# A change to a kernel

A Trainium2 kernel in Tile for eight cores. Each change is traced through the code before it is run; then its result is given, and at the end why.

## The inputs

From the reference program:

~~~python
kernel_name = 'mk_adaln_d1_jaxref_r8_700f6c'
~~~

The reference program's inputs, by name, type and shape, before any split over the cores:

~~~text
L0_attn_hidden_states: bfloat16 [4, 1024, 128]
L0_attn_Wqkv: bfloat16 [384, 128]
L0_attn_bqkv: bfloat16 [384]
L0_attn_Wd: bfloat16 [128, 128]
L0_attn_bd: bfloat16 [128]
L0_ffn_Wq: bfloat16 [512, 128]
L0_ffn_keys: bfloat16 [4, 128, 2, 64]
L0_ffn_down_embed: bfloat16 [2048, 128]
L0_ffn_up_embed: bfloat16 [2048, 128]
L0_ffn_Wg: bfloat16 [512, 128]
L0_ffn_Wu: bfloat16 [512, 128]
L0_ffn_Wd: bfloat16 [128, 512]
L0_c: bfloat16 [4, 128]
L0_wmod: bfloat16 [128, 768]
~~~

## The kernel

This version passes the check below. Parts that the changes do not touch are left out, as marked.

~~~python
import math
import numpy as np
import ml_dtypes
import concourse.bass as bass
import concourse.tile as tile
from concourse import mybir
from concourse.kernels.custom_comms.mesh import tile_mesh_allgather_device, tile_mesh_alltoall_device
BF = mybir.dt.bfloat16
F32 = mybir.dt.float32
U32 = mybir.dt.uint32
Alu = mybir.AluOpType
Act = mybir.ActivationFunctionType
AX = mybir.AxisListType
GRP = [list(range(8))]
NF = 15
def input_shard_spec():
    return {}
def _consts():
    cols = {}
    parts = []
    pos = 0
    def put(name, arr):
        nonlocal pos
        a = np.zeros((128, arr.shape[1]), np.float32)
        a[: arr.shape[0]] = arr
        cols[name] = (pos, arr.shape[1])
        parts.append(a)
        pos += arr.shape[1]
# ... lines 29 to 32 left out
    put("iota", np.tile(np.arange(128, dtype=np.float32)[None], (128, 1)))
# ... lines 34 to 39 left out
    for hh in range(4):
# ... lines 41 to 46 left out
    put("neg", np.tile(np.where(np.arange(32)[None] < loc[:, None], 0.0, -1e30), (1, 8)))
    put("cmask", np.where(np.arange(128)[None] > np.arange(128)[:, None], -1e30, 0.0))
    t = np.arange(1024, dtype=np.float32)
    C, S = np.cos(t), np.sin(t)
    Tq = np.zeros((128, 1024))
    Tk = np.zeros((128, 1024))
    sc = 8.0 ** -0.5
    for hh in range(4):
# ... lines 55 to 72 left out
    cb = np.concatenate(parts, 1)
# ... lines 74 to 87 left out
def kernel(tc, ins, outs):
# ... lines 89 to 91 left out
    cb_np, CC, arr_np = _consts()
    NCB = cb_np.shape[1]
    cbd = nc.inline_tensor(cb_np, name="cbtab")
# ... lines 95 to 98 left out
    cur = [None]
    clk = {"T": 0.0, "V": 0.0, "A": 0.0, "G": 0.0, "-": 0.0}
    def cost(e, op, a, k):
# ... lines 102 to 107 left out
        if e == "T":
            q = a[1].shape[0] <= 32
            return max(0.012, n / 4800) if q else max(0.025, n / 1200)
        if e == "A":
            return 0.06 + n / 1200
        if e == "G":
            return 0.1 + n / 500
        return 0.06 + n / (1700 if n > 600 else 960)
    class Px:
        def __init__(self, eng, e):
            self.eng, self.e = eng, e
        def __getattr__(self, op):
            f, e = getattr(self.eng, op), self.e
            def call(*a, **k):
                if cur[0] is None:
                    return f(*a, **k)
                cur[0].pend.append((e, cost(e, op, a, k), lambda: f(*a, **k)))
            return call
    V, A, G_, T_ = Px(nc.vector, "V"), Px(nc.scalar, "A"), Px(nc.gpsimd, "G"), Px(nc.tensor, "T")
    def defer(fn, wait=0.0):
        if cur[0] is None:
            fn()
        else:
            cur[0].pend.append(("-", wait, fn))
    def mm(o, l, r, start=True, stop=True, **k):
        return T_.matmul(o, l, r, start=start, stop=stop, skip_group_check=True, **k)
    sp_cm = tc.sbuf_pool(name="main", bufs=1)
    sp = sp_cm.__enter__()
    cb = sp.tile([128, NCB], BF, name="cb")
    arr = sp.tile([128, 576], BF, name="arr")
    wqkv = sp.tile([128, 3, 128], BF, name="wqkv")
    bqkv = sp.tile([128, 3], BF, name="bqkv")
    wmod = sp.tile([128, 768], BF, name="wmod")
    call = sp.tile([4, 128], BF, name="call")
    cown = sp.tile([128, 1], BF, name="cown")
    xres = sp.tile([128, 4, 128], BF, name="xres")
    wd_n = sp.tile([128, 128], BF, name="wd_n")
    bd = sp.tile([1, 128], BF, name="bd")
    rla = tc.sbuf_pool(name="rolla", bufs=2)
    ra = rla.__enter__()
    rl = tc.sbuf_pool(name="roll", bufs=2)
    rp = rl.__enter__()
    x_sb = rp.tile([128, 8, 128], BF, name="x_sb", tag="SW")
    xn = rp.tile([128, 8, 128], BF, name="xn", tag="SW")
    down_n = rp.tile([128, 16, 128], BF, name="down_n", tag="Q", bufs=1)
    stg = rp.tile([128, 32, 128], BF, name="stg", tag="Y", bufs=1)
    wq_n, keys_n, wg_n, wu_n, wdf_n = (stg[:, 4 * k : 4 * k + 4, :] for k in range(5))
    up_n = sp.tile([128, 16, 128], BF, name="up_n")
    def C(name, rows=128, a=0, n=None):
        p, w = CC[name]
        return cb[0:rows, p + a : p + a + (w if n is None else n)]
    c0 = CC["Tq"][0]
# ... lines 160 to 166 left out
    nc.scalar.dma_start(out=cb[:, c0:NCB], in_=cbd[:, c0:NCB])
# ... lines 168 to 181 left out
    ident = C("ident")
    iota = C("iota")
    hT = sp.tile([128, 1024], BF, name="hT")
    QF = [sp.tile([128, 1024], BF, name=f"QF{g}") for g in range(2)]
    KF = [sp.tile([128, 1024], BF, name=f"KF{g}") for g in range(2)]
    AV = [sp.tile([128, 64], BF, name=f"AV{i}") for i in range(8)]
    Ep = sp.tile([128, 4, 8, 2, 32], BF, name="Ep")
    dInit = sp.tile([128, 8, 72], BF, name="dInit")
    ones = sp.tile([128, 1], BF, name="ones")
    nc.vector.memset(ones[:], 1.0)
    ones1 = sp.tile([1, 128], BF, name="ones1")
    nc.vector.memset(ones1[:], 1.0)
    nhalf = sp.tile([128, 8], F32, name="nhalf")
    nc.gpsimd.memset(nhalf[:], -0.5)
    send = [sp.tile([64, 8, 32], BF, name=f"send{t}") for t in range(4)]
    recv = [sp.tile([64, 8, 32], BF, name=f"recv{t}") for t in range(4)]
    modv = sp.tile([128, 2], F32, name="modv")
    MOD = sp.tile([128, 512], F32, name="MOD")
    wdT = sp.tile([64, 2, 128], BF, name="wdT")
    BIAS = sp.tile([128, 128], F32, name="BIAS")
    fl3 = lambda t: t.rearrange("p a b -> p (a b)")
    def silu_small(dst, src, shape, tagn):
        th = sp.tile(shape, F32, name="th" + tagn)
        A.activation(th[:], src, Act.Tanh, scale=0.5)
        V.tensor_scalar(th[:], th[:], 1.0, 0.5, Alu.add, Alu.mult)
        V.tensor_tensor(dst, th[:], src, Alu.mult)
    pcm = tc.psum_pool(name="ps", bufs=1)
    pp = pcm.__enter__()
    state = {"lanes": False, "mutex": set()}
    free = ["w"]
    flags = set()
    def S4(nm="S"):
        return pp.tile([128, 4, 512], F32, name=nm, tag="S")
    def TF(nm="TF", shape=(128, 8, 64), dt=F32):
        return pp.tile(list(shape), dt, name=nm, tag="TF")
    def TU(nm="TU", shape=(128, 8, 32), dt=F32):
        return pp.tile(list(shape), dt, name=nm, tag="TU")
    def RAt(nm="RA", shape=(128, 128), dt=F32):
        return pp.tile(list(shape), dt, name=nm, tag="RA")
    def Wt(nm="w", shape=(128, 512), dt=F32, tag=None):
        if tag is None:
            tag = "w"
            if state["lanes"]:
                tag = free.pop(0)
                state["pb"] = tag
        return pp.tile(list(shape), dt, name=nm, tag=tag)
    def rel(b):
        defer(lambda: free.append(b))
    def relp():
        if "pb" in state:
            rel(state.pop("pb"))
    scown = sp.tile([128, 1], BF, name="scown")
    st = sp.tile([128, 8, 6], F32, name="st")
    mv = sp.tile([128, 8, 2], F32, name="mv")
    rstd = sp.tile([128, 8], F32, name="rstd")
    WA = sp.tile([128, 576], BF, name="WA")
    BA = sp.tile([128, 4], F32, name="BA")
    prod = sp.tile([128, 2, 512], BF, name="prod")
    dE = sp.tile([128, 8, 8], F32, name="dE")
    Vs = sp.tile([128, 64, 8], F32, name="Vs")
    gate = {}
    sqs = []
    def stats(c):
        ns = range(c * 4, c * 4 + 4)
        for n in ns:
            nc.vector.bn_stats(st[:, n, :], x_sb[:, n, :])
        for n in ns:
            nc.vector.bn_aggr(mv[:, n, :], st[:, n, :])
        r = slice(c * 4, c * 4 + 4)
        nc.vector.tensor_scalar(rstd[:, r], mv[:, r, 1], 1e-5, None, Alu.add)
        gate["pool"] = nc.gpsimd.tensor_tensor(rstd[:, r], rstd[:, r], nhalf[:, r], Alu.pow)
# ... lines 253 to 271 left out
    def lnorm(c):
        tp = (TF, TU)[c]("tp", (128, 512), BF)
        for n in range(c * 4, c * 4 + 4):
            gate["dve"] = nc.vector.tensor_scalar(xn[:, n, :], x_sb[:, n, :], mv[:, n, 0:1], rstd[:, n : n + 1], Alu.subtract, Alu.mult)
            gate["pe"] = nc.tensor.transpose(tp[:, (n % 4) * 128 : (n % 4) * 128 + 128], xn[:, n, :], ident)
        gate["act"] = nc.scalar.activation(hT[:, c * 512 : c * 512 + 512], tp[:], Act.Identity, bias=modv[:, 0:1], scale=modv[:, 1:2])
    def feats(c):
        cs = slice(c * 512, c * 512 + 512)
        fps = S4("fp") if c == 0 else None
        alt = (TF, TU, RAt, Wt)
        sq4 = rp.tile([128, 4, 512], BF, name="sq4", tag=("XB", "SW")[c], bufs=1 + c)
        for g in range(2):
            for a, (F, T) in enumerate(((QF, "Tq"), (KF, "Tk"))):
                o = a * 2 + g
                fp = fps[:, o, :] if c == 0 else alt[o]("fp", (128, 512))[:]
                mm(fp, WA[:, o * 128 : o * 128 + 128], hT[:, cs])
                if a == 0:
                    nc.vector.scalar_tensor_tensor(F[g][:, cs], fp, BA[:, o : o + 1], C(T)[:, cs], Alu.add, Alu.mult)
                else:
                    fa = rp.tile([128, 512], BF, name="fa", bufs=3)
                    nc.scalar.activation(fa[:], fp, Act.Identity, bias=BA[:, o : o + 1])
                    nc.vector.tensor_tensor(F[g][:, cs], fa[:], C(T)[:, cs], Alu.mult)
                k = a * 2 + g
                sq = sq4[:, k, :]
                if a == 0:
                    nc.scalar.activation(sq, F[g][:, cs], Act.Square)
                else:
                    nc.vector.tensor_tensor(sq, F[g][:, cs], F[g][:, cs], Alu.mult)
                sqs.append((k, c, sq))
    def diagv(c):
        while not free:
            yield 1
        bk = free.pop(0)
        vp = Wt("vp", (128, 4, 64), tag=bk)
        for n in range(4):
            mm(vp[:, n, :], hT[:, (c * 4 + n) * 128 : (c * 4 + n) * 128 + 128], WA[:, 512:576], start=(n == 0))
        A.copy(fl3(Vs[:, c * 32 : c * 32 + 32, :]), fl3(vp[:]))
        rel(bk)
        yield 1
        while not free:
            yield 1
        bk = free.pop(0)
        dg = Wt("dg", (128, 32), tag=bk)
        for g in range(2):
            cs = slice(c * 512, c * 512 + 512)
            V.tensor_tensor(prod[:, g, :], QF[g][:, cs], KF[g][:, cs], Alu.mult)
            for i in range(4):
                k = i * 128
                mm(dg[:, i * 8 + g : i * 8 + 8 : 2], prod[:, g, k : k + 128], C("bones"), start=(g == 0 and i == 0))
        r = slice(c * 4, c * 4 + 4)
        A.activation(fl3(dE[:, r, :]), dg[:], Act.Exp)
        rel(bk)
        V.tensor_tensor(
            dInit[:, r, 0:64].rearrange("p i (h c) -> p i h c", c=8),
            Vs[:, c * 32 : c * 32 + 32, :].rearrange("p (i h) c -> p i h c", i=4),
            dE[:, r, :].unsqueeze(3).to_broadcast([128, 4, 8, 8]),
            Alu.mult,
        )
        defer(lambda: dvd.add(c))
        yield 1
    def guard():
        nm = sp.tile([128, 2], F32, name="nm")
        np_ = S4("np")
        for k, c, sq in sqs:
            mm(np_[32 * k : 32 * k + 32, c, :], C("nq" if k < 2 else "nk"), sq)
        for c in range(2):
            nc.vector.tensor_reduce(nm[:, c : c + 1], np_[:, c, :], axis=AX.X, op=Alu.max)
        nmb = sp.tile([128, 1], BF, name="nmb")
        nc.vector.tensor_tensor(nmb[:], nm[:, 0:1], nm[:, 1:2], Alu.max)
        row = RAt("nrow")
        mm(row[0:1, :], nmb[:], ident)
        rs = sp.tile([1, 128], F32, name="nrs")
        nc.vector.tensor_copy(rs[:], row[0:1, :])
        pr = sp.tile([1, 64], F32, name="npr")
        nc.vector.tensor_tensor(pr[:], rs[:, 0:64], rs[:, 64:128], Alu.mult)
        pm1 = sp.tile([1, 1], F32, name="npm")
        nc.vector.reduce_max(pm1[:], pr[:], axis=AX.X)
        fl = sp.tile([1, 1], mybir.dt.int32, name="nfl")
        nc.vector.tensor_scalar(fl[:], pm1[:], 1000000.0, None, Alu.min)
        rv = nc.values_load(fl[0:1, 0:1], engines=[mybir.EngineType.PE, mybir.EngineType.DVE], min_val=0, max_val=1000000)
        with tc.If(rv > 5625):
            mt = [rp.tile([128, 128], BF, name=f"mt{g}", tag="SW") for g in range(2)]
            for g in range(2):
                nc.vector.memset(mt[g][:], 0.0)
            t2 = rp.tile([128, 128], F32, name="gt", tag="XB", bufs=1)
            m2 = sp.tile([128, 2], F32, name="m2")
            for i in range(8):
                qs = slice(i * 128, i * 128 + 128)
                for g in range(2):
                    for hh in range(4):
                        r = slice(32 * hh, 32 * hh + NF)
                        s_ = S4("sg")
                        sv = s_[:, 0:2, :].rearrange("p a b -> p (a b)")
                        n = (i + 1) * 128
                        for a in range(0, n, 512):
                            w = min(512, n - a)
                            mm(sv[:, a : a + w], QF[g][r, qs], KF[g][r, a : a + w])
                        nc.vector.tensor_tensor(t2[:], sv[:, n - 128 : n], C("cmask"), Alu.add)
                        nc.vector.reduce_max(m2[:, 0:1], t2[:], axis=AX.X)
                        if i:
                            nc.vector.reduce_max(m2[:, 1:2], sv[:, 0 : n - 128], axis=AX.X)
                            nc.vector.tensor_tensor(m2[:, 0:1], m2[:, 0:1], m2[:, 1:2], Alu.max)
                        nc.vector.tensor_scalar(mt[g][:, 32 * hh + 14 : 32 * hh + 15], m2[:, 0:1], -1.0, None, Alu.mult)
                    mp = RAt("mp")
                    mm(mp[:], mt[g][:], ident)
                    nc.vector.tensor_tensor(QF[g][:, qs], QF[g][:, qs], mp[:], Alu.add)
    def packed(c):
        ep = S4("ep")
        for hh in range(4):
            mm(ep[:, hh, 0:256], ident, C("neg"))
        for i in range(4):
            for g in range(2):
                for hh in range(4):
                    r = slice(32 * hh, 32 * hh + NF)
                    for s in range(4):
                        sl = slice((c * 4 + i) * 128 + 32 * s, (c * 4 + i) * 128 + 32 * s + 32)
                        o = (i * 2 + g) * 32
                        mm(ep[32 * s : 32 * s + 32, hh, o : o + 32], QF[g][r, sl], KF[g][r, sl], start=False)
        yield 1
        for hp in range(2):
            A.activation(
                Ep[:, hp * 2 : hp * 2 + 2, c * 4 : c * 4 + 4].rearrange("p h b c d -> p h (b c d)"), ep[:, hp * 2 : hp * 2 + 2, 0:256], Act.Exp
            )
        yield 1
        for hp in range(2):
            V.reduce_sum(
                dZ[:, hp * 2 : hp * 2 + 2, c * 4 : c * 4 + 4, :].rearrange("p h i g -> p h (i g)"),
                Ep[:, hp * 2 : hp * 2 + 2, c * 4 : c * 4 + 4].rearrange("p h i g d -> p h (i g) d"),
                axis=AX.X,
            )
        yield 1
        ready.add(c)
    ETs, TPs, done, ready, dvd = {}, {}, set(), set(), set()
    dZ = sp.tile([128, 4, 8, 2], F32, name="dZ")
    def scores(i):
        while i >= 4 and not (("c", i - 4) in flags and ("t", i - 4) in flags):
            yield 1
        ETs[i] = ET = ra.tile([128, i + 1, 8, 128], BF, name=f"ET{i}", tag=f"ET{i % 4}", bufs=1)
        qs = slice(i * 128, i * 128 + 128)
        for j0 in range(0, i + 1, 4):
            nj = min(4, i + 1 - j0)
            for g in range(2):
                s4 = S4("s_")
                for jj in range(nj):
                    for hh in range(4):
                        r = slice(32 * hh, 32 * hh + NF)
                        js = slice((j0 + jj) * 128, (j0 + jj) * 128 + 128)
                        mm(s4[:, hh, jj * 128 : jj * 128 + 128], KF[g][r, js], QF[g][r, qs], start=(jj == 0))
                yield 1
                for hh in range(4):
                    A.activation(
                        ET[:, j0 : j0 + nj, hh * 2 + g, :], s4[:, hh, 0 : nj * 128].rearrange("p (j q) -> p j q", q=128), Act.Exp
                    )
                    if hh == 1 and nj > 2:
                        yield 1
                yield 1
        done.add(i)
    def tphase(i):
        while i not in done or i // 4 not in ready or i // 4 not in dvd:
            yield 1
        ET = ETs[i]
        PT = (TF, TU)[i % 2]
# ... lines 434 to 437 left out
        Z = PT("Z", (128, 8))
# ... lines 439 to 448 left out
        Zi = ra.tile([128, 8], F32, name="Zi", bufs=4)
        V.reciprocal(Zi[:], Z[:])
        F = ra.tile([128, 8, 32], BF, name="F0")
        FT = ra.tile([128, 8, 32], BF, name="FT0")
# ... lines 453 to 460 left out
        FTT = ra.tile([128, 8, 64], BF, name="FTT1")
        V.tensor_tensor(FTT[:, :, 32:64], FT[:], C("eye32").unsqueeze(1).to_broadcast([128, 8, 32]), Alu.add)
        yield 1
        NT, cur = FT, F
        for k in range(1, 6):
# ... lines 466 to 479 left out
            if k == 5:
                TT = ra.tile([128, 8, 32], BF, name="T5", bufs=4)
                V.tensor_tensor(TT[:], pa[:, :, 32:64], FTT[:, :, 32:64], Alu.add)
                break
            new = ra.tile([128, 8, 64], BF, name=f"FTT{k + 1}") if k > 1 else FTT
            nxt = ra.tile([128, 8, 32], BF, name=f"F{k}")
# ... lines 486 to 499 left out
        TPs[i] = TT, Zi
        flags.add(("t", i))
    def chain(i):
        while i not in TPs:
            yield 1
        ET, (TT, Zi) = ETs[i], TPs[i]
        RA = RAt("RA", (128, 256))
        mm(RA[:, 0:64], ident, dInit[:, i, 0:64])
        for j in range(i):
            for h in range(8):
                mm(RA[:, h * 8 : h * 8 + 8], ET[:, j, h, :], AV[j][:, h * 8 : h * 8 + 8], start=False)
        for s in range(4):
            r = slice(32 * s, 32 * s + 32)
            if s:
                for h in range(8):
                    mm(RA[r, h * 8 : h * 8 + 8], ET[0 : 32 * s, i, h, 32 * s : 32 * s + 32], AV[i][0 : 32 * s, h * 8 : h * 8 + 8], start=False)
            R = ra.tile([128, 64], BF, name="R")
            V.tensor_tensor(
                R[r, :].rearrange("p (h c) -> p h c", c=8),
                RA[r, 0:64].rearrange("p (h c) -> p h c", c=8),
                Zi[r, :].unsqueeze(2).to_broadcast([32, 8, 8]),
                Alu.mult,
            )
            yield 1
            for h in range(8):
                mm(RA[r, 64 + h * 8 : 72 + h * 8], TT[r, h, :], R[r, h * 8 : h * 8 + 8], start=(h == 0))
            V.tensor_copy(AV[i][r, :], RA[r, 64:128])
            yield 1
        mm(RA[0:64, 128:256], AV[i][:], ident)
        V.tensor_copy(fl3(send[i // 2][:, (i % 2) * 4 : (i % 2) * 4 + 4, :]), RA[0:64, 128:256])
        if i % 2 == 1:
            defer(lambda: tile_mesh_alltoall_device(tc, recv[i // 2][:], send[i // 2][:], replica_groups=GRP))
            yield 1
            lanes.append(Lane([ffn(i // 2)], clk["V"] + 5.0, 0.3 + 0.1 * (i // 2)))
        yield 1
        flags.add(("c", i))
    def run(g):
        for _ in g:
            pass
    keysT = sp.tile([128, 4, 128], BF, name="keysT")
    downT = sp.tile([128, 16, 128], BF, name="downT")
    wgT = sp.tile([128, 4, 128], BF, name="wgT")
    wuT = sp.tile([128, 4, 128], BF, name="wuT")
    wdfT = sp.tile([128, 4, 128], BF, name="wdfT")
    wdfull = sp.tile([128, 128], BF, name="wdfull")
    Wc = sp.tile([128, 1024], BF, name="Wc")
    bvb = sp.tile([128, 128], BF, name="bvb")
    xb = sp.tile([128, 4, 128], F32, name="xb")
    gaT, sbT, cbT, gbT = (MOD[:, k * 128 : k * 128 + 128] for k in range(4))
    def prep():
        while not free:
            yield 1
        sc4 = sp.tile([4, 128], F32, name="sc4")
        silu_small(sc4[:], call[:], [4, 128], "b")
        sc3 = sp.tile([4, 3, 128], BF, name="sc3")
        scr = sp.tile([4, 128], F32, name="scr")
# ... lines 556 to 563 left out
        scT = sp.tile([128, 3, 4], BF, name="scT")
# ... lines 565 to 569 left out
        mods = sp.tile([4, 768], F32, name="mods")
        for c, (lo, hi) in enumerate(((0, 512), (512, 768))):
            m4 = Wt("m4")
            for n in range(3):
                mm(m4[0:4, 0 : hi - lo], scT[:, n, :], wmod[:, lo:hi], start=(n == 0), stop=(n == 2))
            A.copy(mods[:, lo:hi], m4[0:4, 0 : hi - lo])
            relp()
# ... lines 577 to 579 left out
        mexp = sp.tile([4, 512], F32, name="mexp")
        mabs = sp.tile([4, 128], F32, name="mabs")
        sgn = sp.tile([4, 128], F32, name="sgn")
        for src, dst in ((256, 0), (640, 384)):
# ... lines 584 to 594 left out
        oneB = sp.tile([4, 128], F32, name="oneB")
        G_.tensor_copy(oneB[:], C("oneB", 4))
        me = Wt("me")
        mm(me[:], oneB[:], mexp[:])
        A.copy(MOD[:], me[:])
        relp()
# ... lines 601 to 603 left out
        def tgrp(dst, srcs):
            t1 = Wt("t1", (128, 1024), BF)
            for n, sr in enumerate(srcs):
                T_.transpose(t1[:, n * 128 : n * 128 + 128], sr, ident)
            A.copy(dst, t1[:, 0 : len(srcs) * 128])
        for a in range(4):
            tgrp(fl3(downT[:, a * 4 : a * 4 + 4, :]), [down_n[:, a * 4 + n, :] for n in range(4)])
            relp()
            yield 1
# ... lines 613 to 634 left out
        t1 = Wt("t1", (128, 1024), BF)
        T_.transpose(t1[:, 0:128], wd_n[:], ident)
        T_.transpose(t1[0:64, 128:256], wd_n[:, 0:64], ident)
        T_.transpose(t1[0:64, 256:384], wd_n[:, 64:128], ident)
        A.copy(wdfull[:], t1[:, 0:128])
        A.copy(fl3(wdT[:]), t1[0:64, 128:384])
# ... lines 641 to 644 left out
        for p in range(2):
            wcp = Wt("wcp")
            for h in range(4):
                r = slice(64 * p, 64 * p + 64)
                mm(wcp[:, h * 128 : h * 128 + 128], wq_n[r, h, :], keysT[r, h, :], start=(h == 0))
            A.copy(Wc[:, p * 512 : p * 512 + 512], wcp[:])
            relp()
# ... lines 652 to 665 left out
    with tc.issue_after(gate["pool"].ins):
        iotaY = sp.tile([128, 128, 32], BF, name="iotaY")
        G_.tensor_copy(iotaY[:], iota.unsqueeze(2).to_broadcast([128, 128, 32]))
    def ffn(t):
        W = Wt
        while "prep" not in flags or (t > 1 and ("f", t - 2) not in flags):
            yield 1
        tanh = t < 3
        xo = rp.tile([128, 128], F32, name="xo", bufs=3)
        rc = rp.tile([64, 2, 128], BF, name="rc")
# ... lines 676 to 687 left out
        st2 = rp.tile([128, 6], F32, name="st2")
        mv2 = rp.tile([128, 2], F32, name="mv2")
        rs2 = rp.tile([128, 1], F32, name="rs2")
# ... lines 691 to 695 left out
        hn = rp.tile([128, 128], F32, name="hn")
# ... lines 697 to 699 left out
        hb = rp.tile([128, 128], BF, name="hb")
# ... lines 701 to 708 left out
        h2 = rp.tile([128, 128], BF, name="h2")
# ... lines 710 to 712 left out
        vx = rp.tile([128, 8, 8], F32, name="vx")
        vi = rp.tile([128, 8, 8], U32, name="vi")
        vf = rp.tile([128, 8, 8], F32, name="vf")
        cand = rp.tile([128, 4, 8, 8], F32, name="cand", bufs=1)
        top = rp.tile([128, 4, 8], F32, name="top")
        pk = rp.tile([128, 4, 8], U32, name="pk")
        SW = rp.tile([128, 16, 128], BF, name="SW")
        sgt = rp.tile([128, 512], BF, name="sgt")
# ... lines 721 to 723 left out
        am = rp.tile([128, 4, 128], BF, name="am")
        for p in range(2):
# ... lines 726 to 731 left out
            sims = rp.tile([128, 512], F32, name="sims", bufs=1)
# ... lines 733 to 747 left out
        def gate_up():
            while "C" in state["mutex"]:
                yield 1
            state["mutex"].add("C")
            for a in range(4):
                while not free:
                    yield 1
                bk = free.pop(0)
                w_ = W("w_", tag=bk)
                for n in range(4):
                    mm(w_[:, n * 128 : n * 128 + 128], downT[:, a * 4 + n, :], h2[:], start=(n == 0))
                yield 1
                swv = SW[:, a * 4 : a * 4 + 4, :]
                wv = w_[:].rearrange("p (b t) -> p b t", t=128)
                if tanh:
                    th = rp.tile([128, 4, 128], F32, name="th", bufs=1)
                    th1 = rp.tile([128, 4, 128], BF, name="th1")
                    wc_ = rp.tile([128, 4, 128], BF, name="wc_")
                    A.activation(fl3(th[:]), w_[:], Act.Tanh, scale=0.5)
                    A.copy(fl3(wc_[:]), w_[:])
                    rel(bk)
                    G_.tensor_scalar(th1[:], th[:], 1.0, None, Alu.add)
                    G_.tensor_tensor(swv, th1[:], wc_[:], Alu.mult)
                else:
                    A.activation(swv, wv, Act.Silu)
                    rel(bk)
                yield 1
            while not free:
                yield 1
            bk = free.pop(0)
            mg = W("mg", tag=bk)
            for n in range(4):
                mm(mg[:, n * 128 : n * 128 + 128], wgT[:, n, :], h2[:], start=(n == 0))
            yield 1
            if tanh:
                th = rp.tile([128, 4, 128], F32, name="th", bufs=1)
                th1 = rp.tile([128, 4, 128], BF, name="th1")
                wc_ = rp.tile([128, 4, 128], BF, name="wc_")
                A.activation(fl3(th[:]), mg[:], Act.Tanh, scale=0.5)
                A.copy(fl3(wc_[:]), mg[:])
                rel(bk)
                G_.tensor_scalar(fl3(th1[:]), fl3(th[:]), 1.0, None, Alu.add)
                G_.tensor_tensor(sgt[:], fl3(th1[:]), fl3(wc_[:]), Alu.mult)
            else:
                A.activation(sgt[:], mg[:], Act.Silu)
                rel(bk)
            yield 1
            while not free:
                yield 1
            bk = free.pop(0)
            mu = W("mu", tag=bk)
            for n in range(4):
                mm(mu[:, n * 128 : n * 128 + 128], wuT[:, n, :], h2[:], start=(n == 0))
            yield 1
            V.scalar_tensor_tensor(fl3(am[:]), sgt[:], 0.5 if tanh else 1.0, mu[:], Alu.mult, Alu.mult)
            rel(bk)
            yield 1
            state["mutex"].discard("C")
            fin.add("g")
        def topk():
            while "B" in state["mutex"]:
                yield 1
            state["mutex"].add("B")
            G_.tensor_copy(vf[:], vi[:])
            V.tensor_tensor(
                cand[:], vx[:, 0:4, :].unsqueeze(3).to_broadcast([128, 4, 8, 8]), vx[:, 4:8, :].unsqueeze(2).to_broadcast([128, 4, 8, 8]), Alu.add
            )
            yield 1
            for h in range(4):
                V.max(top[:, h, :], cand[:, h].rearrange("p a b -> p (a b)"))
            yield 1
            for h in range(4):
                V.max_index(pk[:, h, :], top[:, h, :], cand[:, h].rearrange("p a b -> p (a b)"))
            yield 1
            ij = rp.tile([128, 2, 32], U32, name="ij")
            pkf = pk[:].rearrange("p a b -> p (a b)")
            V.tensor_scalar(ij[:, 0], pkf, 3, None, Alu.logical_shift_right)
            V.tensor_scalar(ij[:, 1], pkf, 7, None, Alu.bitwise_and)
            ijf = rp.tile([128, 2, 32], BF, name="ijf")
            G_.tensor_copy(ijf[:], ij[:])
            pe = rp.tile([128, 4, 8], F32, name="pe")
            V.tensor_tensor(pe[:], top[:], top[:, :, 0:1].to_broadcast([128, 4, 8]), Alu.subtract)
            A.activation(pe[:], pe[:], Act.Exp)
            yield 1
            oh = rp.tile([128, 64, 8], F32, name="oh", bufs=1)
            V.tensor_tensor(
                oh[:], fl3(ijf[:]).unsqueeze(2).to_broadcast([128, 64, 8]), iota[:, 0:8].unsqueeze(1).to_broadcast([128, 64, 8]), Alu.is_equal
            )
            G_.tensor_tensor(
                oh[:].rearrange("p (a k) i -> p a k i", a=8),
                oh[:].rearrange("p (a k) i -> p a k i", a=8),
                vf[:].unsqueeze(2).to_broadcast([128, 8, 8, 8]),
                Alu.mult,
            )
            yield 1
            ps = rp.tile([128, 4], F32, name="psm")
            V.reduce_sum(ps[:], pe[:], axis=AX.X)
            V.reciprocal(ps[:], ps[:])
            if tanh:
                V.tensor_scalar(ps[:], ps[:], 0.5, None, Alu.mult)
            VV = rp.tile([128, 3, 4, 8], BF, name="VV")
            V.tensor_tensor(VV[:, 2], pe[:], ps[:].unsqueeze(2).to_broadcast([128, 4, 8]), Alu.mult)
            yield 2
            ixy = rp.tile([128, 2, 32], F32, name="ixy")
            V.reduce_sum(fl3(ixy[:]), oh[:], axis=AX.X)
            yield 1
            big = rp.tile([128, 32], F32, name="big")
            V.tensor_scalar(big[:], ixy[:, 0], 16.0, 127.0, Alu.is_ge, Alu.mult)
            vfl = VV[:].rearrange("p a b c -> p a (b c)")
            V.tensor_tensor(vfl[:, 1], big[:], ixy[:, 1], Alu.max)
            V.tensor_scalar(vfl[:, 0], ixy[:, 0], 15.0, None, Alu.min)
            yield 1
            state["mutex"].discard("B")
            res.append(vfl)
        res = []
        fin = set()
        me = cur[0]
        lanes.append(Lane([gate_up()], clk["T"], me.pen + 0.05))
        lanes.append(Lane([topk()], clk["V"], me.pen))
        while not res or "g" not in fin:
            yield 1
# ... lines 869 to 877 left out
        vts = rp.tile([128, 3, 32], BF, name="vts")
        V.tensor_copy(fl3(vts[:]), vt[:, 0:96])
        rel(bk)
        pm = rp.tile([128, 4, 32], BF, name="pm")
# ... lines 882 to 886 left out
        X = rp.tile([128, 16, 32], BF, name="X", bufs=1)
        V.tensor_tensor(X[:], iotaY[:, 0:16, :], vts[:, 0].unsqueeze(1).to_broadcast([128, 16, 32]), Alu.is_equal)
        yield 1
        XB = rp.tile([128, 4, 16, 32], BF, name="XB", bufs=1)
# ... lines 891 to 896 left out
        Y = rp.tile([128, 128, 32], BF, name="Y", bufs=1)
# ... lines 898 to 901 left out
        Q = rp.tile([128, 16, 128], BF, name="Q", bufs=1)
# ... lines 903 to 927 left out
        fo = rp.tile([128, 128], F32, name="fo")
        V.tensor_tensor(fo[:], o_[:, 0:128], gbT, Alu.mult)
        rel(bk)
        ob = rp.tile([128, 128], BF, name="ob")
        V.tensor_tensor(ob[:], fo[:], xo[:], Alu.add)
        every = rp.tile([128, 8, 128], BF, name="every")
# ... lines 934 to 940 left out
    class Lane:
        def __init__(self, gens, ready=0.0, pen=0.0):
            self.q, self.ready, self.pen, self.pend, self.blk = list(gens), ready, pen, [], False
        def head(self):
# ... lines 945 to 961 left out
        def issue(self):
            e, c, fn = self.pend.pop(0)
            t = max(self.ready, clk[e]) if e != "-" else self.ready
            fn()
            t += c
            while e == "T" and self.pend and self.pend[0][0] == "T" and c < 0.3:
                _, c2, fn = self.pend.pop(0)
                fn()
                c += c2
                t += c2
            if e != "-":
                clk[e] = t
            lag = 0.0 if e == "-" or (self.pend and self.pend[0][0] == e) else 0.18
            self.ready = t + lag
            state["last"] = t + lag
    lanes = []
    def tail():
        while ("c", 7) not in flags:
            yield 1
        free.extend(["TF", "TU", "RA"])
    def schedule():
        idle = 0
        while True:
            best = None
            for l in list(lanes):
                h = l.head()
                if h is None:
                    if not l.q:
                        lanes.remove(l)
                    continue
                if h[0] == "-":
                    l.issue()
                    best = None
                    break
                k = (max(l.ready, clk[h[0]]) + l.pen, l.pen)
                if best is None or k < best[0]:
                    best = (k, l)
            else:
                if best is not None:
                    idle = 0
                    best[1].issue()
                    continue
                idle += 1
                if not lanes:
                    return
                assert idle < 20, [l.q for l in lanes]
# ... lines 1008 to 1012 left out
    ENG = mybir.EngineType
    state["lanes"], state["last"] = True, 0.0
    with tc.manual_schedule(engines={ENG.PE, ENG.DVE, ENG.Activation}):
        lanes.append(Lane([chain(i) for i in range(8)], 0.0, 0.0))
        lanes.append(Lane([tphase(i) for i in range(0, 8, 2)], 0.0, 0.1))
        lanes.append(Lane([tphase(i) for i in range(1, 8, 2)], 0.0, 0.12))
        lanes.append(Lane([packed(0), scores(0), scores(1), packed(1)] + [scores(i) for i in range(2, 8)], 0.0, 0.2))
        lanes.append(Lane([diagv(0), diagv(1)], 0.0, 0.15))
        lanes.append(Lane([prep()], 6.0, 0.6))
        lanes.append(Lane([tail()]))
        schedule()
    for cm in (pcm, rl, rla, sp_cm):
        cm.__exit__(None, None, None)
~~~

## The check

Each version is built for the chip and then run in the instruction-level simulator with its race detector on. The run must end, and the outputs must be finite and agree with the reference within bounds. A version can fail by a data race, a semaphore race, a deadlock, NaN or inf, wrong values, a read of memory that it has not written, or a refusal by the build. The simulator fills memory that was never written with NaN and refuses most reads of bytes that still belong to an earlier tile. Tile gives a tile its slot at its first write; tiles of one tag take their slots in the order in which the code first writes them, while other ready work may be reordered; a deadlock over slots is found when the kernel is built.

## Change 1, to the kernel above

~~~diff
--- before.py
+++ after.py
@@ -133,7 +133,8 @@
         return T_.matmul(o, l, r, start=start, stop=stop, skip_group_check=True, **k)
     sp_cm = tc.sbuf_pool(name="main", bufs=1)
     sp = sp_cm.__enter__()
-    cb = sp.tile([128, NCB], BF, name="cb")
+    NC0 = CC["Tq"][0]
+    cb = sp.tile([128, NC0], BF, name="cb")
     arr = sp.tile([128, 576], BF, name="arr")
     wqkv = sp.tile([128, 3, 128], BF, name="wqkv")
     bqkv = sp.tile([128, 3], BF, name="bqkv")
@@ -147,8 +148,8 @@
     ra = rla.__enter__()
     rl = tc.sbuf_pool(name="roll", bufs=2)
     rp = rl.__enter__()
-    x_sb = rp.tile([128, 8, 128], BF, name="x_sb", tag="SW")
-    xn = rp.tile([128, 8, 128], BF, name="xn", tag="SW")
+    x_sb, xn = (rp.tile([128, 8, 128], BF, name=n, tag="SW", bufs=3) for n in ("x_sb", "xn"))
+    tab = rp.tile([128, 2048], BF, name="tab", tag="SW", bufs=3)
     down_n = rp.tile([128, 16, 128], BF, name="down_n", tag="Q", bufs=1)
     stg = rp.tile([128, 32, 128], BF, name="stg", tag="Y", bufs=1)
     wq_n, keys_n, wg_n, wu_n, wdf_n = (stg[:, 4 * k : 4 * k + 4, :] for k in range(5))
@@ -164,7 +165,7 @@
     nc.sync.dma_start(out=cown[:], in_=ins["L0_c"][bass.ds(bidx, 1), :].rearrange("o p -> p o"))
     nc.scalar.dma_start(out=wmod[:], in_=ins["L0_wmod"][:, :])
     nc.sync.dma_start(out=bqkv[:], in_=ins["L0_attn_bqkv"].rearrange("(s p) -> p s", p=128))
-    nc.scalar.dma_start(out=cb[:, c0:NCB], in_=cbd[:, c0:NCB])
+    nc.scalar.dma_start(out=tab[:], in_=cbd[:, c0:NCB])
     nc.sync.dma_start(out=call[:], in_=ins["L0_c"][:, :])
     nc.sync.dma_start(out=wd_n[:], in_=ins["L0_attn_Wd"][:, :])
     nc.sync.dma_start(out=bd[:], in_=ins["L0_attn_bd"].rearrange("(o d) -> o d", o=1))
@@ -210,8 +211,8 @@
     state = {"lanes": False, "mutex": set()}
     free = ["w"]
     flags = set()
-    def S4(nm="S"):
-        return pp.tile([128, 4, 512], F32, name=nm, tag="S")
+    def S2(nm, g):
+        return pp.tile([128, 2, 512], F32, name=nm, tag="SA" if g == 0 else "SB")
     def TF(nm="TF", shape=(128, 8, 64), dt=F32):
         return pp.tile(list(shape), dt, name=nm, tag="TF")
     def TU(nm="TU", shape=(128, 8, 32), dt=F32):
@@ -277,20 +278,20 @@
         gate["act"] = nc.scalar.activation(hT[:, c * 512 : c * 512 + 512], tp[:], Act.Identity, bias=modv[:, 0:1], scale=modv[:, 1:2])
     def feats(c):
         cs = slice(c * 512, c * 512 + 512)
-        fps = S4("fp") if c == 0 else None
+        fps = [S2("fp", 0), S2("fp", 1)] if c == 0 else None
         alt = (TF, TU, RAt, Wt)
-        sq4 = rp.tile([128, 4, 512], BF, name="sq4", tag=("XB", "SW")[c], bufs=1 + c)
+        sq4 = rp.tile([128, 4, 512], BF, name="sq4", tag=("XB", "SW")[c], bufs=(1, 3)[c])
         for g in range(2):
             for a, (F, T) in enumerate(((QF, "Tq"), (KF, "Tk"))):
                 o = a * 2 + g
-                fp = fps[:, o, :] if c == 0 else alt[o]("fp", (128, 512))[:]
+                fp = fps[a][:, g, :] if c == 0 else alt[o]("fp", (128, 512))[:]
                 mm(fp, WA[:, o * 128 : o * 128 + 128], hT[:, cs])
                 if a == 0:
-                    nc.vector.scalar_tensor_tensor(F[g][:, cs], fp, BA[:, o : o + 1], C(T)[:, cs], Alu.add, Alu.mult)
+                    nc.vector.scalar_tensor_tensor(F[g][:, cs], fp, BA[:, o : o + 1], tab[:, 1024 * a + c * 512 : 1024 * a + c * 512 + 512], Alu.add, Alu.mult)
                 else:
                     fa = rp.tile([128, 512], BF, name="fa", bufs=3)
                     nc.scalar.activation(fa[:], fp, Act.Identity, bias=BA[:, o : o + 1])
-                    nc.vector.tensor_tensor(F[g][:, cs], fa[:], C(T)[:, cs], Alu.mult)
+                    nc.vector.tensor_tensor(F[g][:, cs], fa[:], tab[:, 1024 * a + c * 512 : 1024 * a + c * 512 + 512], Alu.mult)
                 k = a * 2 + g
                 sq = sq4[:, k, :]
                 if a == 0:
@@ -331,7 +332,7 @@
         yield 1
     def guard():
         nm = sp.tile([128, 2], F32, name="nm")
-        np_ = S4("np")
+        np_ = S2("np", 0)
         for k, c, sq in sqs:
             mm(np_[32 * k : 32 * k + 32, c, :], C("nq" if k < 2 else "nk"), sq)
         for c in range(2):
@@ -350,7 +351,7 @@
         nc.vector.tensor_scalar(fl[:], pm1[:], 1000000.0, None, Alu.min)
         rv = nc.values_load(fl[0:1, 0:1], engines=[mybir.EngineType.PE, mybir.EngineType.DVE], min_val=0, max_val=1000000)
         with tc.If(rv > 5625):
-            mt = [rp.tile([128, 128], BF, name=f"mt{g}", tag="SW") for g in range(2)]
+            mt = [rp.tile([128, 128], BF, name=f"mt{g}", tag="SW", bufs=3) for g in range(2)]
             for g in range(2):
                 nc.vector.memset(mt[g][:], 0.0)
             t2 = rp.tile([128, 128], F32, name="gt", tag="XB", bufs=1)
@@ -360,8 +361,8 @@
                 for g in range(2):
                     for hh in range(4):
                         r = slice(32 * hh, 32 * hh + NF)
-                        s_ = S4("sg")
-                        sv = s_[:, 0:2, :].rearrange("p a b -> p (a b)")
+                        s_ = S2("sg", hh % 2)
+                        sv = s_[:].rearrange("p a b -> p (a b)")
                         n = (i + 1) * 128
                         for a in range(0, n, 512):
                             w = min(512, n - a)
@@ -376,21 +377,21 @@
                     mm(mp[:], mt[g][:], ident)
                     nc.vector.tensor_tensor(QF[g][:, qs], QF[g][:, qs], mp[:], Alu.add)
     def packed(c):
-        ep = S4("ep")
+        ep = S2("ep", 0)
         for hh in range(4):
-            mm(ep[:, hh, 0:256], ident, C("neg"))
+            mm(ep[:, hh // 2, hh % 2 * 256 : hh % 2 * 256 + 256], ident, C("neg"), start=(hh % 2 == 0))
         for i in range(4):
             for g in range(2):
                 for hh in range(4):
                     r = slice(32 * hh, 32 * hh + NF)
                     for s in range(4):
                         sl = slice((c * 4 + i) * 128 + 32 * s, (c * 4 + i) * 128 + 32 * s + 32)
-                        o = (i * 2 + g) * 32
-                        mm(ep[32 * s : 32 * s + 32, hh, o : o + 32], QF[g][r, sl], KF[g][r, sl], start=False)
+                        o = (hh % 2 * 8 + i * 2 + g) * 32
+                        mm(ep[32 * s : 32 * s + 32, hh // 2, o : o + 32], QF[g][r, sl], KF[g][r, sl], start=False)
         yield 1
         for hp in range(2):
             A.activation(
-                Ep[:, hp * 2 : hp * 2 + 2, c * 4 : c * 4 + 4].rearrange("p h b c d -> p h (b c d)"), ep[:, hp * 2 : hp * 2 + 2, 0:256], Act.Exp
+                Ep[:, hp * 2 : hp * 2 + 2, c * 4 : c * 4 + 4].rearrange("p h b c d -> p h (b c d)"), ep[:, hp, :].rearrange("p (h x) -> p h x", h=2), Act.Exp
             )
         yield 1
         for hp in range(2):
@@ -401,33 +402,34 @@
             )
         yield 1
         ready.add(c)
-    ETs, TPs, done, ready, dvd = {}, {}, set(), set(), set()
+    ETs, TPs, done, ready, dvd = {}, {}, {}, set(), set()
     dZ = sp.tile([128, 4, 8, 2], F32, name="dZ")
-    def scores(i):
+    def scores(i, g):
         while i >= 4 and not (("c", i - 4) in flags and ("t", i - 4) in flags):
             yield 1
-        ETs[i] = ET = ra.tile([128, i + 1, 8, 128], BF, name=f"ET{i}", tag=f"ET{i % 4}", bufs=1)
+        if i not in ETs:
+            ETs[i] = ra.tile([128, i + 1, 8, 128], BF, name=f"ET{i}", tag=f"ET{i % 4}", bufs=1)
+        ET = ETs[i]
         qs = slice(i * 128, i * 128 + 128)
-        for j0 in range(0, i + 1, 4):
-            nj = min(4, i + 1 - j0)
-            for g in range(2):
-                s4 = S4("s_")
-                for jj in range(nj):
-                    for hh in range(4):
-                        r = slice(32 * hh, 32 * hh + NF)
-                        js = slice((j0 + jj) * 128, (j0 + jj) * 128 + 128)
-                        mm(s4[:, hh, jj * 128 : jj * 128 + 128], KF[g][r, js], QF[g][r, qs], start=(jj == 0))
-                yield 1
-                for hh in range(4):
-                    A.activation(
-                        ET[:, j0 : j0 + nj, hh * 2 + g, :], s4[:, hh, 0 : nj * 128].rearrange("p (j q) -> p j q", q=128), Act.Exp
-                    )
-                    if hh == 1 and nj > 2:
-                        yield 1
-                yield 1
-        done.add(i)
+        for j0 in range(0, i + 1, 2):
+            nj = min(2, i + 1 - j0)
+            s4 = S2("s_", g)
+            for jj in range(nj):
+                for hh in (0, 2, 1, 3):
+                    r = slice(32 * hh, 32 * hh + NF)
+                    js = slice((j0 + jj) * 128, (j0 + jj) * 128 + 128)
+                    o = (hh % 2 * nj + jj) * 128
+                    mm(s4[:, hh // 2, o : o + 128], KF[g][r, js], QF[g][r, qs], start=(jj == 0 and hh % 2 == 0))
+            for b in range(2):
+                A.activation(
+                    ET[:, j0 : j0 + nj, 4 * b + g : 4 * b + g + 3 : 2, :].rearrange("p j h q -> p h j q"),
+                    s4[:, b, 0 : nj * 256].rearrange("p (h j q) -> p h j q", h=2, j=nj),
+                    Act.Exp,
+                )
+            yield 1
+        done[i] = done.get(i, 0) + 1
     def tphase(i):
-        while i not in done or i // 4 not in ready or i // 4 not in dvd:
+        while done.get(i) != 2 or i // 4 not in ready or i // 4 not in dvd:
             yield 1
         ET = ETs[i]
         PT = (TF, TU)[i % 2]
@@ -530,7 +532,7 @@
         if i % 2 == 1:
             defer(lambda: tile_mesh_alltoall_device(tc, recv[i // 2][:], send[i // 2][:], replica_groups=GRP))
             yield 1
-            lanes.append(Lane([ffn(i // 2)], clk["V"] + 5.0, 0.3 + 0.1 * (i // 2)))
+            lanes.append(Lane([ffn(i // 2)], clk["V"] + 5.0, 0.15 + 0.03 * (i // 2)))
         yield 1
         flags.add(("c", i))
     def run(g):
@@ -572,7 +574,7 @@
             m4 = Wt("m4")
             for n in range(3):
                 mm(m4[0:4, 0 : hi - lo], scT[:, n, :], wmod[:, lo:hi], start=(n == 0), stop=(n == 2))
-            A.copy(mods[:, lo:hi], m4[0:4, 0 : hi - lo])
+            V.tensor_copy(mods[:, lo:hi], m4[0:4, 0 : hi - lo])
             relp()
             yield 1
             while not free:
@@ -596,7 +598,7 @@
         G_.tensor_copy(oneB[:], C("oneB", 4))
         me = Wt("me")
         mm(me[:], oneB[:], mexp[:])
-        A.copy(MOD[:], me[:])
+        V.tensor_copy(MOD[:], me[:])
         relp()
         yield 1
         while not free:
@@ -605,7 +607,7 @@
             t1 = Wt("t1", (128, 1024), BF)
             for n, sr in enumerate(srcs):
                 T_.transpose(t1[:, n * 128 : n * 128 + 128], sr, ident)
-            A.copy(dst, t1[:, 0 : len(srcs) * 128])
+            V.tensor_copy(dst, t1[:, 0 : len(srcs) * 128])
         for a in range(4):
             tgrp(fl3(downT[:, a * 4 : a * 4 + 4, :]), [down_n[:, a * 4 + n, :] for n in range(4)])
             relp()
@@ -636,8 +638,8 @@
         T_.transpose(t1[:, 0:128], wd_n[:], ident)
         T_.transpose(t1[0:64, 128:256], wd_n[:, 0:64], ident)
         T_.transpose(t1[0:64, 256:384], wd_n[:, 64:128], ident)
-        A.copy(wdfull[:], t1[:, 0:128])
-        A.copy(fl3(wdT[:]), t1[0:64, 128:384])
+        V.tensor_copy(wdfull[:], t1[:, 0:128])
+        V.tensor_copy(fl3(wdT[:]), t1[0:64, 128:384])
         relp()
         yield 1
         while not free:
@@ -647,7 +649,7 @@
             for h in range(4):
                 r = slice(64 * p, 64 * p + 64)
                 mm(wcp[:, h * 128 : h * 128 + 128], wq_n[r, h, :], keysT[r, h, :], start=(h == 0))
-            A.copy(Wc[:, p * 512 : p * 512 + 512], wcp[:])
+            V.tensor_copy(Wc[:, p * 512 : p * 512 + 512], wcp[:])
             relp()
             yield 1
             while not free:
@@ -668,7 +670,7 @@
         G_.tensor_copy(iotaY[:], iota.unsqueeze(2).to_broadcast([128, 128, 32]))
     def ffn(t):
         W = Wt
-        while "prep" not in flags or (t > 1 and ("f", t - 2) not in flags):
+        while "prep" not in flags or (t > 1 and ("m", t - 2) not in flags):
             yield 1
         tanh = t < 3
         xo = rp.tile([128, 128], F32, name="xo", bufs=3)
@@ -716,12 +718,12 @@
         cand = rp.tile([128, 4, 8, 8], F32, name="cand", bufs=1)
         top = rp.tile([128, 4, 8], F32, name="top")
         pk = rp.tile([128, 4, 8], U32, name="pk")
-        SW = rp.tile([128, 16, 128], BF, name="SW")
+        SW = rp.tile([128, 16, 128], BF, name="SW", bufs=3)
         sgt = rp.tile([128, 512], BF, name="sgt")
         while "A" in state["mutex"]:
             yield 1
         state["mutex"].add("A")
-        am = rp.tile([128, 4, 128], BF, name="am")
+        am = rp.tile([128, 4, 128], BF, name="am", bufs=3)
         for p in range(2):
             while not free:
                 yield 1
@@ -760,14 +762,10 @@
                 swv = SW[:, a * 4 : a * 4 + 4, :]
                 wv = w_[:].rearrange("p (b t) -> p b t", t=128)
                 if tanh:
-                    th = rp.tile([128, 4, 128], F32, name="th", bufs=1)
-                    th1 = rp.tile([128, 4, 128], BF, name="th1")
-                    wc_ = rp.tile([128, 4, 128], BF, name="wc_")
+                    th = rp.tile([128, 4, 128], F32, name="th", bufs=2)
                     A.activation(fl3(th[:]), w_[:], Act.Tanh, scale=0.5)
-                    A.copy(fl3(wc_[:]), w_[:])
+                    V.scalar_tensor_tensor(swv, th[:], 1.0, wv, Alu.add, Alu.mult)
                     rel(bk)
-                    G_.tensor_scalar(th1[:], th[:], 1.0, None, Alu.add)
-                    G_.tensor_tensor(swv, th1[:], wc_[:], Alu.mult)
                 else:
                     A.activation(swv, wv, Act.Silu)
                     rel(bk)
@@ -780,14 +778,10 @@
                 mm(mg[:, n * 128 : n * 128 + 128], wgT[:, n, :], h2[:], start=(n == 0))
             yield 1
             if tanh:
-                th = rp.tile([128, 4, 128], F32, name="th", bufs=1)
-                th1 = rp.tile([128, 4, 128], BF, name="th1")
-                wc_ = rp.tile([128, 4, 128], BF, name="wc_")
+                th = rp.tile([128, 4, 128], F32, name="th", bufs=2)
                 A.activation(fl3(th[:]), mg[:], Act.Tanh, scale=0.5)
-                A.copy(fl3(wc_[:]), mg[:])
+                V.scalar_tensor_tensor(sgt[:], fl3(th[:]), 1.0, mg[:], Alu.add, Alu.mult)
                 rel(bk)
-                G_.tensor_scalar(fl3(th1[:]), fl3(th[:]), 1.0, None, Alu.add)
-                G_.tensor_tensor(sgt[:], fl3(th1[:]), fl3(wc_[:]), Alu.mult)
             else:
                 A.activation(sgt[:], mg[:], Act.Silu)
                 rel(bk)
@@ -862,9 +856,12 @@
         res = []
         fin = set()
         me = cur[0]
-        lanes.append(Lane([gate_up()], clk["T"], me.pen + 0.05))
+        lanes.append(Lane([gate_up()], clk["T"], me.pen + 0.02))
         lanes.append(Lane([topk()], clk["V"], me.pen))
         while not res or "g" not in fin:
+            yield 1
+        flags.add(("m", t))
+        while t > 1 and ("f", t - 2) not in flags:
             yield 1
         vfl = res[0]
         while not free:
@@ -993,7 +990,7 @@
                     l.issue()
                     best = None
                     break
-                k = (max(l.ready, clk[h[0]]) + l.pen, l.pen)
+                k = (max(l.ready, clk[h[0]]) + l.pen - 0.1 * max(0.0, clk[h[0]] - l.ready), l.pen)
                 if best is None or k < best[0]:
                     best = (k, l)
             else:
@@ -1014,11 +1011,12 @@
     state["lanes"], state["last"] = True, 0.0
     with tc.manual_schedule(engines={ENG.PE, ENG.DVE, ENG.Activation}):
         lanes.append(Lane([chain(i) for i in range(8)], 0.0, 0.0))
-        lanes.append(Lane([tphase(i) for i in range(0, 8, 2)], 0.0, 0.1))
-        lanes.append(Lane([tphase(i) for i in range(1, 8, 2)], 0.0, 0.12))
-        lanes.append(Lane([packed(0), scores(0), scores(1), packed(1)] + [scores(i) for i in range(2, 8)], 0.0, 0.2))
-        lanes.append(Lane([diagv(0), diagv(1)], 0.0, 0.15))
-        lanes.append(Lane([prep()], 6.0, 0.6))
+        lanes.append(Lane([tphase(i) for i in range(0, 8, 2)], 0.0, 0.05))
+        lanes.append(Lane([tphase(i) for i in range(1, 8, 2)], 0.0, 0.08))
+        lanes.append(Lane([packed(0), scores(0, 0), scores(1, 0), packed(1)] + [scores(i, 0) for i in range(2, 8)], 0.0, 0.1))
+        lanes.append(Lane([scores(i, 1) for i in range(8)], 0.0, 0.11))
+        lanes.append(Lane([diagv(0), diagv(1)], 0.0, 0.1))
+        lanes.append(Lane([prep()], 6.0, 0.15))
         lanes.append(Lane([tail()]))
         schedule()
     for cm in (pcm, rl, rla, sp_cm):
~~~

### Trace

1. Hunks in order.
 - `cb` shrinks to `NC0` columns.
 - `x_sb`, `xn` and the new `tab` share tag SW with bufs=3, and the table DMA goes to `tab`.
 - `S4` (4 banks, tag S) becomes `S2` (2 banks, tags SA and SB).
 - `feats` reads `tab`, and `sq4` uses SW with bufs 3.
 - `guard` uses SA/SB.
 - `packed` puts two heads in one bank.
 - `scores(i, g)` splits over two lanes, two heads per bank, and `done` counts to 2.
 - `prep` evacuates by DVE instead of ACT.
 - `ffn(t)` starts on `("m", t-2)`, with SW and `am` at bufs 3.
 - `gate_up` replaces an ACT copy and two GpSimd operations with one DVE operation.
 - A wait on `("f", t-2)` moves to mid-`ffn`.
 - Scheduler key and penalties change.

2. PSUM space. Before: S 4 banks plus TF, TU, RA and w, 8 in all. After: SA 2, SB 2 and the same four, again 8. It fits.

3. SBUF space. `cb` loses 2048 bf16 columns, 4096 bytes. SW goes from two to three slots of 4096 bytes, +4096. `th` gains 2048, `am` gains 1024, and `th1` and `wc_` at two slots of 1024 each give back 4096. The total falls by 1024 bytes.

4. Does `tab` hold what `C("Tq")` and `C("Tk")` gave? Offset `1024 * a + c * 512` gives Tq at a=0 and Tk at a=1, if the two are the last 2048 columns. The puts are in left-out lines of `_consts`; `cbd[:, c0:NCB]` must be 2048 wide. This cannot be closed on the printed lines and is not counted as a fault.

5. SW slots. `x_sb`, `tab` and `xn` take three without waiting. `sq4` of c=1 is first written while `tab` is still needed by `feats(1)`. Could that be a cycle? Slots come from a free pool, and `x_sb` and `xn` have their last printed reads in `lnorm`, which makes the `hT` half that `feats(1)` consumes. A slot is free without `tab`. The `mt` tiles come after all `tab` reads.

6. `feats(0)`: `fps[a][:, g, :]` gives four distinct banks, each written once with start. `np_` and `sg` fit in two banks; `sv` reaches 1024 columns, exactly two.

7. `packed` flags. hh=0 starts bank 0, columns 0-255, clearing the whole bank's bits. hh=1 writes 256-511 with start False onto clear bits and overwrites. hh=2 and 3 do the same in bank 1. `o` peaks at (8+7)*32 = 480, ending at 512. The `Exp` reads `ep[:, hp, :]` as (h x), matching heads 2hp and 2hp+1. Values are right.

8. `scores` indices. For i=0, nj=1: offsets 0 for hh=0 and 128 for hh=1; the read spans 256. For nj=2: hh=0 at 0 and 128, hh=1 at 256 and 384; the read spans 512. Destination `4 * b + g : 4 * b + g + 3 : 2` gives 4b+g and 4b+g+2, equal to hh*2+g, ending at most at 8. i=7 makes four trips of nj=2. Only hh=0 and hh=2 start at jj=0, and both precede hh=1 and 3. Written bits are right.

9. Which array tiles write those banks? In `scores`, `r = slice(32 * hh, 32 * hh + NF)` is 15 partitions starting at 0, 32, 64 or 96, so each hh is its own row tile, with 128 output partitions. Previously `s4[:, hh, ...]` gave each row tile its own bank. Now the issue order for jj=0 is hh=0 to bank 0, hh=2 to bank 1, hh=1 to bank 0 columns 256-383, hh=3 to bank 1. The first and third writes go to one bank, all four quadrants, from row tiles 0 and 32. No wait stands between them: they are bare `mm` calls in one lane, and `issue` runs PE entries back to back.

10. Does PE queue order close that? The Trainium skill's PSUM page says different row tiles may not access one bank at the same time, that software must synchronise them, and that two such writes into one bank × quadrant raise `PSUM_COLLISION` from four fp32 columns per matmul. Its TensorE page measures matmuls in distinct row groups starting about 4 ns apart, while 128 columns take over 50 ns. One intervening matmul does not separate them. Tile gives two PE writes queue order only, which is not enough across row tiles. The hh order (0, 2, 1, 3) alternates banks but leaves hh=0 and hh=1 overlapping.

11. `packed` has the same shape. For i=0, g=0: hh=0 writes quadrants s=0..3 of bank 0 from row tile 0, then hh=1 writes the same four quadrants of bank 0 from row tile 32, with 32 columns each. (hh=0, s=0) and (hh=1, s=0) are four issues apart with no wait. The old code used `ep[:, hh, ...]`, so this too is new. The `chain` matmuls, by contrast, change row tile between s values only across a DVE round trip through `R` and `AV`.

12. Are other old writes comparable? `wcp` keeps one row tile per p. In `guard`, each hh takes a fresh tile whose slot waits for the preceding reads. Neither answers step 10. The matmuls of `tphase` are left out.

13. `ETs[i]` is made by whichever lane arrives first, and both wait for `("c", i-4)` and `("t", i-4)`. `done.get(i) != 2` makes `tphase` wait for both halves.

14. DVE replacements. `scalar_tensor_tensor(swv, th[:], 1.0, wv, ...)` computes (th+1)*w, as before, with one PSUM input and SBUF output: legal. The bank is released after it. `th` with two slots is written and read within one lane under mutex C. The `prep` copies read PSUM on DVE, also legal.

15. Earlier `ffn` start. `xo`, SW and `am` live past `("m", t)`. For t=3, a slot of t=0, 1 or 2 must be free; `("m", 1)` does not imply `("f", 0)`. But lane 3 is appended only after `chain(7)`, with `clk["V"] + 5.0`, far behind lane 0, which also has the lowest ffn penalty. `VV` at two slots is read just after `("m", t-2)` for t=2 and 3. A slot deadlock is possible, but nothing printed leads to it. The new wait sits before `free.pop`, so no bank is held in it.

16. Weighing. Indices, written bits, space and operand rules hold. The one definite breach is steps 9 to 11: two row tiles write one bank × quadrant unordered, first in `packed(0)` or a `scores` trip. It occurs on every schedule; what is uncertain is whether the simulator's detector models row-tile overlap inside one engine. A slot deadlock ranks second. The forecast is a PSUM bank conflict, at moderate confidence.

Verdict before the run: it fails with a data race (chance of passing: 44 in 100).

### Result

The version failed with a data race.

~~~text
concourse.bass_interp.WorkerRaceCondition: Worker process crashed during simulation: 1 (exit code 1), 2 (exit code 1), 3 (exit code 1), 4 (exit code 1), 5 (exit code 1), 6 (exit code 1), 7 (exit code 1), 8 (exit code 1)
Worker 1 raised bass_rust.PsumBankConflict: PSUM bank conflict (core 0): PE WRITE(s__866) and the earlier PE WRITE(s__866) both use PSUM bank 6, partitions 0-31, and nothing orders them: the earlier instruction is PE instruction #82 and engine PE is only synchronized with PE instructions through #68. PSUM collision: two Tensor Engine matmuls from different row tiles (stationary operands at SBUF partitions 0 and 32, tiling mode 32x128) write the same PSUM bank quadrant (partitions 0-127 and 0-127) without ordering. The PE array runs different row tiles of one tiling mode concurrently; on trn2 t [cut]
Prior Instruction I-874 :  PE Matmult wait:S[PE_88]>=145 out=[dt.float32@s__866_set:[[1024, 128], [1, 128]]] in=[dt.bfloat16@QF1_151_set:[[1024, 15], [1, 128]], dt.bfloat16@KF1_153_set:[[1024, 15], [1, 128]]] start_tensor_calc=True stop_tensor_calc=True tile_size=(32, 128) tile_position=(0, 0) ldweights=False  layer=timed_kernel
Current Instruction I-876 :  PE Matmult out=[dt.float32@s__866_set+128:[[1024, 128], [1, 128]]] in=[dt.bfloat16@QF1_151_set+32768:[[1024, 15], [1, 128]], dt.bfloat16@KF1_153_set+32768:[[1024, 15], [1, 128]]] start_tensor_calc=False stop_tensor_calc=True tile_size=(32, 128) tile_position=(32, 0) ldweights=False  layer=timed_kernel
Prior Instruction Traceback:
File "kernel.py", line 1021, in kernel
schedule()
File "kernel.py", line 999, in schedule
best[1].issue()
File "kernel.py", line 962, in issue
fn()
File "kernel.py", line 124, in <lambda>
cur[0].pend.append((e, 
~~~

## Trying a fix

Step 9 found this fault: I-874 is hh=0 of `scores(0, 1)`, position (0, 0), and I-876 is hh=1, position (32, 0), column 128 of `s__866`, both in bank 6. Step 11's `packed` shares it. Each bank needs one row tile per tile lifetime.

~~~diff
--- before.py
+++ after.py
@@ -378,21 +378,22 @@
                     nc.vector.tensor_tensor(QF[g][:, qs], QF[g][:, qs], mp[:], Alu.add)
     def packed(c):
-        ep = S2("ep", 0)
-        for hh in range(4):
-            mm(ep[:, hh // 2, hh % 2 * 256 : hh % 2 * 256 + 256], ident, C("neg"), start=(hh % 2 == 0))
-        for i in range(4):
-            for g in range(2):
-                for hh in range(4):
-                    r = slice(32 * hh, 32 * hh + NF)
-                    for s in range(4):
-                        sl = slice((c * 4 + i) * 128 + 32 * s, (c * 4 + i) * 128 + 32 * s + 32)
-                        o = (hh % 2 * 8 + i * 2 + g) * 32
-                        mm(ep[32 * s : 32 * s + 32, hh // 2, o : o + 32], QF[g][r, sl], KF[g][r, sl], start=False)
-        yield 1
         for hp in range(2):
+            ep = S2("ep", 0)
+            for b in range(2):
+                mm(ep[:, b, 0:256], ident, C("neg"))
+            for i in range(4):
+                for g in range(2):
+                    for b in range(2):
+                        hh = 2 * hp + b
+                        r = slice(32 * hh, 32 * hh + NF)
+                        for s in range(4):
+                            sl = slice((c * 4 + i) * 128 + 32 * s, (c * 4 + i) * 128 + 32 * s + 32)
+                            o = (i * 2 + g) * 32
+                            mm(ep[32 * s : 32 * s + 32, b, o : o + 32], QF[g][r, sl], KF[g][r, sl], start=False)
+            yield 1
             A.activation(
-                Ep[:, hp * 2 : hp * 2 + 2, c * 4 : c * 4 + 4].rearrange("p h b c d -> p h (b c d)"), ep[:, hp, :].rearrange("p (h x) -> p h x", h=2), Act.Exp
+                Ep[:, hp * 2 : hp * 2 + 2, c * 4 : c * 4 + 4].rearrange("p h b c d -> p h (b c d)"), ep[:, :, 0:256], Act.Exp
             )
-        yield 1
+            yield 1
         for hp in range(2):
             V.reduce_sum(
@@ -405,5 +406,5 @@
     ETs, TPs, done, ready, dvd = {}, {}, {}, set(), set()
     dZ = sp.tile([128, 4, 8, 2], F32, name="dZ")
-    def scores(i, g):
+    def scores(i, hp):
         while i >= 4 and not (("c", i - 4) in flags and ("t", i - 4) in flags):
             yield 1
@@ -414,14 +415,16 @@
         for j0 in range(0, i + 1, 2):
             nj = min(2, i + 1 - j0)
-            s4 = S2("s_", g)
+            s4 = S2("s_", hp)
             for jj in range(nj):
-                for hh in (0, 2, 1, 3):
-                    r = slice(32 * hh, 32 * hh + NF)
-                    js = slice((j0 + jj) * 128, (j0 + jj) * 128 + 128)
-                    o = (hh % 2 * nj + jj) * 128
-                    mm(s4[:, hh // 2, o : o + 128], KF[g][r, js], QF[g][r, qs], start=(jj == 0 and hh % 2 == 0))
+                for g in range(2):
+                    for b in range(2):
+                        hh = 2 * hp + b
+                        r = slice(32 * hh, 32 * hh + NF)
+                        js = slice((j0 + jj) * 128, (j0 + jj) * 128 + 128)
+                        o = (g * nj + jj) * 128
+                        mm(s4[:, b, o : o + 128], KF[g][r, js], QF[g][r, qs], start=(jj == 0 and g == 0))
             for b in range(2):
                 A.activation(
-                    ET[:, j0 : j0 + nj, 4 * b + g : 4 * b + g + 3 : 2, :].rearrange("p j h q -> p h j q"),
+                    ET[:, j0 : j0 + nj, 4 * hp + 2 * b : 4 * hp + 2 * b + 2, :].rearrange("p j h q -> p h j q"),
                     s4[:, b, 0 : nj * 256].rearrange("p (h j q) -> p h j q", h=2, j=nj),
                     Act.Exp,
~~~

Each lane of `scores` now takes two values of hh, one per bank, and both g of that hh share its row tile. `packed` makes two passes, one hh per bank; the second tile waits for the first `Exp`. Space stays at eight banks and every column read is written. The hidden risk is in the left-out `tphase` matmuls, which the first race kept from view. Chance of passing: 77 in 100.

The patched version passed the check.

The run confirms that the patched `scores` and `packed` pass the check; it was not run on a chip, and neither hunk was tested alone. It cures the fault: in `scores` and `packed` no 32-row tile shares a bank with another inside one PSUM tile. The try's "Each bank needs one row tile" is too strong, since a real wait would also serve, and each `ep` bank first takes the 128-row `ident` matmul. The patch gives up two values of `hh` per bank (a `scores` bank now holds both g of one `hh`), and the overlap of `packed`'s two halves, which now take turns in SA. No other printed place needs the same mend.

## Why change 1 failed

The deciding rule stands in the message and in the Trainium skill's PSUM page: different row tiles of one tiling mode may not write one bank quadrant unordered, and queue order does not provide that order. The original kernel was protected by `s4[:, hh, ...]` and `ep[:, hh, ...]`, one bank per `hh`.

A chip would report this too: the skill measured error 1004 at four or more fp32 columns per matmul; these write 128.

The trace in hindsight. Steps 9 and 10 decided it, and they hold, though the columns 256-383 of step 9 apply only for nj=2: the failing trip has nj=1, and its second write takes columns 128-255. The other figures agree on a recount: `o` at most 480, and 1024 bytes saved.

The failing result settles step 16's doubt: the detector does model row tiles inside PE. It also picks the place step 16 left open, a `scores` trip. The `packed` fault of step 11 was not reported, and was mended without a run that showed it.

Step 15 is wrong on one point: the lane of `ffn(3)` is appended inside `chain(7)`, before `("c", 7)` is set, not after it. The possible slot deadlock of that step did not occur: change 1 itself was built and reached the simulator, and the patched version, which keeps the change's `ffn` waits as they were, was built and passed. The runs thus show no second fault behind the first.

Step 4 rested on left-out lines of `_consts`, and step 5 partly on left-out lines; the pass bears both out as far as the check reaches.

To carry over. When a change packs several matmul outputs into fewer PSUM banks, list for each bank the start partition and the tiling mode of every stationary operand; writes from two different row tiles of one tiling mode into one bank and quadrant need a wait or an explicit drain between them, not just queue order.
